# A change to a kernel

A Trainium2 kernel in raw Bass. Each change is traced through the code before it is run; then its result is given, and at the end why.

## The inputs

From the reference program:

~~~python
kernel_name = 'mk_xattn_ffn_d1_seqx_r8_3afa29'
~~~

The reference program's inputs, by name, type and shape:

~~~text
x: float32 [4, 256, 256]
itok_BxS_13_99985: int32 [4, 256]
ctx_2048: float32 [4, 256, 256]
L0_ffn_sw1: float32 [341, 256]
L0_ffn_sw2: float32 [256, 341]
L0_ffn_sw3: float32 [341, 256]
L0_ffn_ew1: float32 [8, 341, 256]
L0_ffn_ew2: float32 [8, 256, 341]
L0_ffn_ew3: float32 [8, 341, 256]
L0_ffn_wr: float32 [8, 256]
~~~

## The kernel

This version passes the check below. Parts that the changes do not touch are left out, as marked.

~~~python
from collections import namedtuple
from contextlib import ExitStack
import concourse.bass as bass
from concourse import mybir
P = 128
T = 1024
D = 256
KD = D // P
TT = T // P
CE = 4
VOCAB = 12500
VSTEP = VOCAB // CE
E = 8
TOPK = 2
H = D * 4 // 3
HP = H + H % 2
NHC = -(-H // P)
HC = [min(c * P, H - P) for c in range(NHC)]
# ... lines 19 to 25 stand in the diff
UNITS = KD + 1
UNIT_AT = [u * U1 for u in range(UNITS)] + [KD * U1 + NHC * D]
BIG = 3.0e38
# ... lines 29 to 31 left out
i32 = mybir.dt.int32
u32 = mybir.dt.uint32
ALU = mybir.AluOpType
ACT = mybir.ActivationFunctionType
AX = mybir.AxisListType.X
Tile = namedtuple("Tile", "n p before")
def tile(g, c):
    return Tile(g * 2 + c, c % 2, g + c // 2)
def build(nc, x_d, ids_d, ctx_d, w13_d, w2_d, wr_d, out_d):
    es = ExitStack()
    with es:
        def sb(name, shape, dt=fp32):
            return es.enter_context(nc.sbuf_tensor(name, shape, dt))
        def sem(name):
            return es.enter_context(nc.semaphore(name))
        x2_dram = nc.dram_tensor("x2_rows", (T, D), fp32).ap()
        h2_dram = nc.dram_tensor("h2_rows", (T, D), fp32).ap()
        ctx_hi = sb("ctx_hi", [P, KD, CE * D], f32r)
        ctx_lo = sb("ctx_lo", [P, KD, CE * D], f32r)
        w13_hi = sb("w13_hi", [P, E + 1, KD * U1], f32r)
        w13_lo = sb("w13_lo", [P, E + 1, KD * U1], f32r)
        w2_hi = sb("w2_hi", [P, E + 1, NHC * D], f32r)
        w2_lo = sb("w2_lo", [P, E + 1, NHC * D], f32r)
        stage = sb("stage", [P, UNIT_AT[-1]])
        wr_sb = sb("wr_sb", [P, KD, E])
        rows = sb("rows", [P, 2, D])
        normed = sb("normed", [P, 2, D])
        inT_hi = sb("inT_hi", [P, 2, D], f32r)
        inT_lo = sb("inT_lo", [P, 2, D], f32r)
# ... lines 61 to 78 left out
        ids = sb("ids", [P, TT], i32)
        idf = sb("idf", [P, TT])
        ge = sb("ge", [P, CE + 1, TT])
# ... lines 82 to 102 stand in the diff
        ssum = sb("ssum", [P, TT])
        tp = sb("tp", [P, TOPK, TT])
        gate = sb("gate", [P, TOPK, TT])
        tpx = sb("tpx", [P, TOPK, TT, E])
        cmpk = sb("cmpk", [P, E, TT])
        ntl = sb("ntl", [P, E])
# ... lines 109 to 125 stand in the diff
        dst = sb("dst", [P, RT], u32)
        sgate = sb("sgate", [P, RT])
        ps = es.enter_context(nc.psum_tensor("ps", [P, 8, 512], fp32))
        ps_in = ps[:, 0, :]
        ps_up = [ps[:, 1:3, :], ps[:, 3:5, :]]
        ps_y4 = ps[:, 3:5, :]
# ... lines 132 to 137 stand in the diff
        s_ones, s_iota = sem("ones_made"), sem("iota_made")
        s_const, s_eye, s_pad = sem("constants"), sem("matrices_made"), sem("pads_zeroed")
        s_unit = [sem(f"unit_loaded{u}") for u in range(UNITS)]
        s_uhi, s_ulo = sem("unit_hi_done"), sem("unit_lo_done")
        s_idf, s_ge, s_mine = sem("idf"), sem("ge"), sem("mine")
        s_x = [sem("x_loaded0"), sem("x_loaded1")]
        s_xres = [sem(f"x_residual_loaded{b}") for b in range(NX)]
        s_var1, s_var2 = sem("var1"), sem("var2")
        s_pick0, s_pickp, s_x2p = sem("picked0"), sem("picked_part"), sem("x2_part")
        s_st1, s_mv1, s_rs, s_n1 = sem("stats1"), sem("mv1"), sem("rstd"), sem("normed1")
        s_A1, s_hi1, s_lo1 = sem("in_transposed1"), sem("inT_hi1"), sem("inT_lo1")
        s_B1, s_pick, s_silu1, s_hid1 = sem("up1"), sem("picked"), sem("silu1"), sem("hid1")
        s_C1, s_hhi1, s_hlo1 = sem("hid_transposed1"), sem("hidT_hi1"), sem("hidT_lo1")
        s_D1, s_acc1, s_x2 = sem("down1"), sem("x2_partial"), sem("x2_ready")
        s_st2, s_mv2, s_h2 = sem("stats2"), sem("mv2"), sem("h2_ready")
        s_E1, s_h2T, s_F1, s_lg = sem("h2_transposed"), sem("h2T_copied"), sem("logits"), sem("logits_copied")
        s_x2st = [sem(f"x2_stored{b}") for b in range(NX)]
        s_h2st = [sem("h2_stored0"), sem("h2_stored1")]
        s_rows = [sem("rows_loaded0"), sem("rows_loaded1")]
        s_res = [sem("residual_loaded0"), sem("residual_loaded1")]
        s_gath = [sem("rows_gathered0"), sem("rows_gathered1")]
        s_A, s_hi, s_lo = sem("in_transposed"), sem("inT_hi_done"), sem("inT_lo_done")
        s_B, s_silu, s_hid = sem("up_done"), sem("silu_done"), sem("hid_done")
        s_C, s_hhi, s_hlo = sem("hid_transposed"), sem("hidT_hi_done"), sem("hidT_lo_done")
        s_D, s_y = sem("down_done"), sem("y_ready")
        s_init = [sem("sums_started0"), sem("sums_started1")]
        s_spare = sem("spare_rows_written")
# ... lines 165 to 173 stand in the diff
            return part_[0][:, e, u * U1:(u + 1) * U1] if u < KD else part_[1][:, e, :]
        def pipeline(eng, first, lo, hi, end, count, step):
            def peeled(i):
                def at(k):
                    n = i + k
                    return Tile(n, n % 2, n // 2) if 0 <= n < count else None
                step(at)
            for i in range(first, lo):
                peeled(i)
            if hi > lo:
                with eng.Fori(lo // 2, hi // 2) as g:
                    for c in (0, 1):
                        step(lambda k: tile(g, c + k))
            for i in range(hi, end):
                peeled(i)
        HI, LO = (w13_hi, w2_hi), (w13_lo, w2_lo)
        @block.sync
        def _(sp):
            def load_expert(e):
                for u in range(UNITS):
                    if e > 0:
                        sp.wait_ge(s_ulo, (e - 1) * UNITS + u + 1)
                    if u < KD:
                        to = stage[:, UNIT_AT[u]:UNIT_AT[u + 1]].rearrange("p (a h) -> p a h", a=2)
                        sp.dma_start(to[:, :, 0:H], w13_d[e, u * P:(u + 1) * P, :, :]).then_inc(s_unit[u], 16)
                    else:
                        to = stage[:, UNIT_AT[u]:UNIT_AT[u + 1]].rearrange("p (c d) -> p c d", c=NHC)
                        full = w2_d[e, 0:(NHC - 1) * P, :].rearrange("(c p) d -> p c d", p=P)
                        sp.dma_start(to[:, 0:NHC - 1, :], full).then_inc(s_unit[u], 16)
                        sp.dma_start(to[P - LAST:P, NHC - 1, :], w2_d[e, (NHC - 1) * P:H, :]).then_inc(s_unit[u], 16)
            def load_rows(j):
                sp.dma_start(rows[:, j.p, :], h2_dram[bass.ts(j.n, P), :]).then_inc(s_rows[j.p], 16)
            raw = stage[:, 0:KD * CE * D].rearrange("p (k n) -> p k n", k=KD)
            sp.dma_start(rows[:, 0, :], x_d[0:P, :]).then_inc(s_x[0], 16)
# ... lines 208 to 210 left out
            sp.dma_start(rows[:, 1, :], x_d[P:2 * P, :]).then_inc(s_x[1], 16)
            for n in range(NX):
                sp.dma_start(x2[:, n, :], x_d[bass.ts(n, P), :]).then_inc(s_xres[n], 16)
# ... lines 214 to 225 stand in the diff
                if at(2):
                    sp.wait_ge(s_A, at(0).n + 1)
                    load_rows(at(2))
                if j := at(-2):
                    sp.wait_ge(s_y, j.n + 1)
                    sp.dma_start(out_d[bass.ts(j.n, P), :], y_sb[:, j.p, :]).then_inc(s_init[j.p], 16)
                    if at(0):
# ... lines 233 to 240 left out
            sp.wait_ge(s_added, 16 * RT)
        @block.gpsimd
        def _(pool):
            pool.memset(ones[:, :], 1.0).then_inc(s_ones, 1)
            one = dict(allow_small_or_imprecise_dtypes=True)
            pool.iota(iota[:, :], [[1, P]], base=0, channel_multiplier=0, **one).then_inc(s_iota, 1)
            pool.iota(part[:, :], [[1, 1]], base=0, channel_multiplier=1, **one).then_inc(s_iota, 1)
# ... lines 248 to 263 stand in the diff
                    pool.wait_ge(s_ctxlo, CE)
                    pads = stage[:, 0:KD * U1].rearrange("p (m h) -> p m h", h=HP)[:, :, H:HP]
                    pool.memset(pads, 0.0).then_inc(s_pad, 1)
                    pool.memset(stage[0:P - LAST, UNIT_AT[-1] - D:], 0.0).then_inc(s_pad, 1)
# ... lines 268 to 270 left out
                if 1 in cols:
                    pool.wait_ge(s_var1, i + 3)
# ... lines 273 to 285 stand in the diff
                    n = r + 2
                    pool.wait_ge(s_A, n + TT - 1)
                    pool.indirect_dma_start(out=rows[:, n % 2, :], out_offset=None, in_=h2_dram,
                                            in_offset=bass.IndirectOffsetOnAxis(ap=src[:, n:n + 1], axis=0),
                                            ).then_inc(s_gath[n % 2], 16)
                if r - 3 >= 0:
# ... lines 292 to 299 left out
                    pool.indirect_dma_start(out=out_d, in_=y_sb[:, n % 2, :], in_offset=None,
                                            out_offset=bass.IndirectOffsetOnAxis(ap=dst[:, n:n + 1], axis=0),
                                            compute_op=ALU.add).then_inc(s_added, 16)
        @block.scalar
        def _(act):
            def load_x(t):
                act.dma_start(rows[:, t % 2, :], x_d[bass.ts(t, P), :]).then_inc(s_x[t % 2], 16)
            def high(n):
                e, u = divmod(n, UNITS)
                act.wait_ge(s_unit[u], (16 if u < KD else 32) * (e + 1))
                act.activation(unit(u, HI, e), stage[:, UNIT_AT[u]:UNIT_AT[u + 1]], ACT.Copy).then_inc(s_uhi, 1)
# ... lines 311 to 314 left out
            def ctx_high(e):
                cols = slice(e * D, (e + 1) * D)
                act.wait_ge(s_ctx[e], 16)
                act.activation(ctx_hi[:, :, cols], raw[:, :, cols], ACT.Copy).then_inc(s_ctxhi, 1)
            for e in range(CE // 2):
                ctx_high(e)
            def ffn(at):
                if j := at(0):
                    act.wait_ge(s_B, j.n + 1)
                    if not (isinstance(j.n, int) and j.n == 0):
                        act.wait_ge(s_hid, j.n)
                    act.activation(silu[:, :], ps_up[j.p][:, 0, 0:HP], ACT.Silu).then_inc(s_silu, 1)
                if j := at(1):
                    act.wait_ge(s_A, j.n + 1)
                    act.activation(inT_hi[:, j.p, :], ps_in[:, 0:D], ACT.Copy).then_inc(s_hi, 1)
                if j := at(-1):
                    act.wait_ge(s_C, j.n + 1)
                    act.activation(hidT_hi[:, j.p, :], ps_hid[:, 0:NHC * P], ACT.Copy).then_inc(s_hhi, 1)
            for i in range(-1, TT + 3):
                a, b, c, e = i + 1, i, i - 1, i - 3
# ... lines 335 to 340 stand in the diff
                    act.dma_start(x2_dram[bass.ts(e, P), :], x2[:, e % NX, :]).then_inc(s_x2st[e % NX], 16)
                if NX <= b - 1 < TT:
                    act.wait_ge(s_x2st[(b - 1) % NX], 16 * ((b - 1) // NX))
                    act.dma_start(x2[:, (b - 1) % NX, :], x_d[bass.ts(b - 1, P), :]).then_inc(s_xres[(b - 1) % NX], 16)
                if 0 <= i - 1 <= E:
                    high(i * UNITS - 1)
                if 0 <= b < TT:
# ... lines 348 to 350 left out
                    act.activation(picked[:, :], ps_up[0][:, 0, 0:D], ACT.Copy,
                                   scale=mine[:, b, 0:1]).then_inc(s_pick0, 1)
                if 0 <= a < TT:
                    act.wait_ge(s_A1, a + 1)
                    act.activation(inT_hi[:, a % 2, :], ps_in[:, 0:D], ACT.Copy).then_inc(s_hi1, 1)
                    if a == 0:
                        for e_ in range(CE // 2, CE):
# ... lines 358 to 365 stand in the diff
                        act.wait_ge(s_F1, e)
                    act.activation(h2T[:, :], ps_y[:, 0:D], ACT.Copy).then_inc(s_h2T, 1)
                if i == 0:
                    act.wait_ge(s_pad, 2)
                if 0 <= i <= E:
                    high(i * UNITS)
                if 0 <= b < TT:
                    act.wait_ge(s_pick, b + 1)
                    act.activation(silu[:, 0:D], picked[:, :], ACT.Silu).then_inc(s_silu1, 1)
# ... lines 375 to 384 stand in the diff
            def link(ins):
                steps[0] += 1
                ins.then_inc(s_dv, 1)
                dve.wait_ge(s_dv, steps[0])
            def stats1(n):
                p = n % 2
                dve.wait_ge(s_x[p], 16 * (n // 2 + 1))
                dve.bn_stats(stats[:, p, :], rows[:, p, :]).then_inc(s_st1, 1)
# ... lines 393 to 397 left out
                dve.tensor_scalar(var[:, p, 1:2], mv[:, p, 1:2], EPS, None, ALU.add).then_inc(s_var1, 1)
                yield
            def stats_h2(n):
# ... lines 401 to 408 left out
                dve.tensor_scalar(var[:, p, 0:1], mv2[:, p, 1:2], EPS, None, ALU.add).then_inc(s_var2, 1)
                yield
            def norm1(n):
# ... lines 412 to 415 left out
                dve.tensor_scalar(normed[:, p, :], rows[:, p, :], mv[:, p, 0:1], rstd[:, p, 1:2], ALU.subtract,
                                  ALU.mult).then_inc(s_n1, 1)
            def norm_h2(n):
# ... lines 419 to 422 left out
                dve.tensor_scalar(h2[:, p, :], x2[:, n % NX, :], mv2[:, p, 0:1], rstd[:, p, 0:1], ALU.subtract,
                                  ALU.mult).then_inc(s_h2, 1)
# ... lines 425 to 432 left out
            dve.tensor_scalar(below[:, :], iota[:, :], part[:, 0:1], None, ALU.is_gt).then_inc(s_eye, 1)
# ... lines 434 to 436 left out
            for e in range(1, CE):
                last = dve.tensor_scalar(ge[:, e, :], idf[:, :], float(e * VSTEP), None, ALU.is_ge)
# ... lines 439 to 444 left out
            def ctx_low(e):
                cols = slice(e * D, (e + 1) * D)
                dve.wait_ge(s_ctxhi, e + 1)
                dve.tensor_tensor(ctx_lo[:, :, cols], raw[:, :, cols], ctx_hi[:, :, cols].bitcast(fp32),
                                  ALU.subtract).then_inc(s_ctxlo, 1)
# ... lines 450 to 453 left out
            def pick(out, src4, n, start, done_part, done):
                for e in range(start, CE):
                    at_ = src4[:, e // 2, (e % 2) * D:(e % 2 + 1) * D]
# ... lines 457 to 465 left out
            def ffn(at, shared=None):
                if j := at(1):
                    dve.wait_ge(s_hi, j.n + 1)
                    dve.tensor_tensor(inT_lo[:, j.p, :], ps_in[:, 0:D], inT_hi[:, j.p, :].bitcast(fp32),
                                      ALU.subtract).then_inc(s_lo, 1)
                if j := at(-1):
                    dve.wait_ge(s_hhi, j.n + 1)
                    dve.tensor_tensor(hidT_lo[:, j.p, :], ps_hid[:, 0:NHC * P], hidT_hi[:, j.p, :].bitcast(fp32),
                                      ALU.subtract).then_inc(s_hlo, 1)
                if j := at(0):
                    dve.wait_ge(s_silu, j.n + 1)
                    dve.tensor_tensor(hid[:, j.p, 0:HP], silu[:, :], ps_up[j.p][:, 1, 0:HP], ALU.mult).then_inc(s_hid, 1)
                if j := at(-2):
                    dve.wait_ge(s_D, j.n + 1)
                    if shared:
                        dve.wait_ge(s_res[j.p], 16 * (j.before + 1))
                        if j.n >= 2:
                            dve.wait_ge(s_init[j.p], 16 * j.before)
                        dve.tensor_tensor(y_sb[:, j.p, :], ps_y[:, 0:D], x2[:, j.p, :], ALU.add).then_inc(s_y, 1)
                    else:
                        r = j.n - TT
                        if isinstance(r, int) and r < 2:
                            dve.wait_ge(s_init[j.p], 16 * (TT // 2))
                        else:
# ... lines 490 to 501 stand in the diff
                in_turn(pick(picked[:, :], ps_up[0], b, 1, s_pickp, s_pick) if 0 <= b < TT else (),
                        stats_h2(d) if 0 <= d < TT else ())
                if 0 <= a < TT:
                    dve.wait_ge(s_hi1, a + 1)
                    dve.tensor_tensor(inT_lo[:, a % 2, :], ps_in[:, 0:D], inT_hi[:, a % 2, :].bitcast(fp32),
                                      ALU.subtract).then_inc(s_lo1, 1)
# ... lines 508 to 511 left out
                if 0 <= b < TT:
                    dve.wait_ge(s_silu1, b + 1)
                    dve.tensor_tensor(hid[:, b % 2, 0:D], silu[:, 0:D], picked[:, :], ALU.mult).then_inc(s_hid1, 1)
                if 0 <= d < TT:
# ... lines 516 to 523 stand in the diff
            def wide(x, shape):
                return x.to_broadcast(shape)
            def all_e(x):
# ... lines 527 to 546 stand in the diff
                link(dve.reciprocal(ssum[:, :], ssum[:, :]))
                link(dve.tensor_tensor(sm[:, :, :], sm[:, :, :], all_e(ssum[:, :]), ALU.mult))
            def gates2():
                for k in range(TOPK):
                    last = dve.tensor_tensor(tpx[:, k, :, :], sm[:, :, :], oh[:, k, :, :], ALU.mult)
                link(last)
                link(dve.tensor_reduce(tp[:, :, :], tpx[:, :, :, :], AX, ALU.add))
                link(dve.tensor_tensor(ssum[:, :], tp[:, 0, :], tp[:, 1, :], ALU.add))
                link(dve.reciprocal(ssum[:, :], ssum[:, :]))
                link(dve.tensor_tensor(gate[:, :, :], tp[:, :, :], ssum[:, :].unsqueeze(1).to_broadcast([P, TOPK, TT]),
                                       ALU.mult))
            def bases():
                dve.wait_ge(s_rank, 1)
                count = ps_r[:, TT * E:(TT + 1) * E]
# ... lines 561 to 611 stand in the diff
                    return Tile(n, n % 2, n // 2) if 0 <= n < NT else None
                ffn(at, shared=i - 2 < TT)
                for turn in turns.get(i, []):
                    turn()
            pipeline(dve, TT + 2, TT + 4, NT - 1, NT + 2, NT, ffn)
        @block.tensor
        def _(pe):
            def products(out, terms, done):
                n = len(terms) * 3
                q = 0
                for (ah, al), (bh, bl) in terms:
                    for a, b in ((ah, bh), (ah, bl), (al, bh)):
                        last = pe.matmul(out, a, b, start=q == 0, stop=q == n - 1)
                        q += 1
                if done is not None:
                    last.then_inc(done, 1)
            def transposes(out, of, starts, done):
                for c, at_ in enumerate(starts):
                    last = pe.transpose(out[:, c * P:(c + 1) * P], of[:, at_:at_ + P], ident[:, :])
                last.then_inc(done, 1)
            def both(hi, lo, p, k):
                return hi[:, p, k * P:(k + 1) * P], lo[:, p, k * P:(k + 1) * P]
            def four(out, hi, lo, p, done, first=False):
                for b in range(2):
# ... lines 636 to 638 left out
                    terms = [(both(hi, lo, p, k), (ctx_hi[:, k, cols], ctx_lo[:, k, cols])) for k in range(KD)]
                    products(out[:, b, :], terms, done if b else None)
            def layer1(i):
                a, b, c, d, e, f = i + 1, i, i - 1, i - 1, i - 3, i - 4
                if 0 <= c < TT:
                    pe.wait_ge(s_hid1, c + 1)
# ... lines 645 to 650 stand in the diff
                        pe.wait_ge(s_pick, b)
                    four(ps_up[0], inT_hi, inT_lo, b % 2, s_B1, first=b == 0)
                if 0 <= a < TT:
                    pe.wait_ge(s_n1, a + 1)
                    if a:
                        pe.wait_ge(s_lo1, a)
                    transposes(ps_in, normed[:, a % 2, :], range(0, D, P), s_A1)
                if 0 <= e < TT:
                    pe.wait_ge(s_h2, e + 1)
                    if e:
                        pe.wait_ge(s_h2T, e)
                    transposes(ps_y, h2[:, e % 2, :], range(0, D, P), s_E1)
                if 0 <= f < TT:
                    if f == 0:
                        pe.wait_ge(s_wr, 16)
                    else:
                        pe.wait_ge(s_lg, f)
                    pe.wait_ge(s_h2T, f + 1)
                    for k in range(KD):
# ... lines 670 to 675 stand in the diff
                        pe.wait_ge(s_x2, d)
                    four(ps_y4, hidT_hi, hidT_lo, d % 2, s_D1)
            def rank():
                pe.wait_ge(s_taken, 1)
                pe.wait_ge(s_lg, TT)
                out = ps_r[:, 0:(TT + 1) * E].rearrange("p (t e) -> p t e", e=E)
                pe.matmul(out, below[:, :], taken[:, :, :], start=True, stop=False)
                for t in range(TT):
                    n = TT - t
                    last = pe.matmul(out[:, t + 1:, :], ones[:, :],
# ... lines 686 to 699 stand in the diff
                return pe.value_load(te[0:1, bass.ds(j.n - TT, 1)], min_val=1, max_val=E)
            def rows_ready(j):
                if isinstance(j.n, int) and j.n < TT:
                    pe.wait_ge(s_rows[j.p], 16 * (j.before + 1))
# ... lines 704 to 717 stand in the diff
                        pe.wait_ge(s_hlo, j.n)
                    transposes(ps_hid, hid[:, j.p, :], HC, s_C)
                if j := at(-2):
                    pe.wait_ge(s_hlo, j.n + 1)
                    if not (isinstance(j.n, int) and j.n == 0):
                        pe.wait_ge(s_y, j.n)
                    terms = [(both(hidT_hi, hidT_lo, j.p, c),
# ... lines 725 to 762 stand in the diff
                ffn(at)
            pipeline(pe, TT + 2, TT + 2, TT + 2, NT + 2, NT, ffn)
# ... lines 765 to 790 left out
~~~

## The check

Each version is built for the chip and then run in the instruction-level simulator with its race detector on. The run must end, and the outputs must be finite and agree with the reference within bounds. A version can fail by a data race, a semaphore race, a deadlock, NaN or inf, wrong values, a read of memory that it has not written, or a refusal by the build. The simulator fills memory that was never written with NaN and refuses most reads of bytes that still belong to an earlier tile.

## Change 1, to the kernel above

~~~diff
--- before.py
+++ after.py
@@ -19,7 +19,7 @@
 LAST = H - (NHC - 1) * P
 RT = (TOPK * T + E * (P - 1)) // P
 NT = TT + RT
-WARM = (32, 16)
+WARM = (32, 16, 24)
 NX = 3
 EPS = 1e-5
 U1 = 2 * HP
@@ -82,21 +82,18 @@
         mine = sb("mine", [P, TT, CE])
         iota = sb("iota", [P, P])
         part = sb("part", [P, 1])
-        trash = sb("trash", [P, 1])
-        ntrash = sb("ntrash", [P, 1])
-        tok1 = sb("tok1", [P, TT])
+        spare = sb("spare", [P, 1])
+        nspare = sb("nspare", [P, 1])
+        tile1 = sb("tile1", [P, TT])
         k128 = sb("k128", [P, E, TT])
-        rev = sb("rev", [P, E])
         ident = sb("ident", [P, P])
         below = sb("below", [P, P], bf16)
         ones = sb("ones", [P, P], bf16)
         ones8 = sb("ones8", [P, E])
         lg = sb("lg", [P, TT, E])
-        lgx = sb("lgx", [P, TT, E])
-        m = sb("m", [P, TOPK, TT])
-        eq = sb("eq", [P, TT, E])
-        wq = sb("wq", [P, TT, E])
-        best = sb("best", [P, TT])
+        top8 = sb("top8", [P, TT, E])
+        top8_at = sb("top8_at", [P, TT, E], u32)
+        chosen = sb("chosen", [P, TOPK, TT])
         oh = sb("oh", [P, TOPK, TT, E])
         taken = sb("taken", [P, TT + 1, E], bf16)
         sm = sb("sm", [P, TT, E])
@@ -109,17 +106,25 @@
         fend = sb("fend", [P, E])
         base = sb("base", [P, E])
         slot_e = sb("slot_e", [P, TT, E])
-        pos = sb("pos", [P, TOPK, TT])
-        posi = sb("posi", [P, TOPK * TT], i32)
+        pos = sb("pos", [P, TOPK, TT], i32)
         loi = sb("loi", [P, TOPK * TT], i32)
         hii = sb("hii", [P, TOPK * TT], i32)
         lof = sb("lof", [P, TOPK * TT])
-        hif = sb("hif", [P, TOPK * TT])
+        gpart = sb("gpart", [P, 2, TOPK * TT], bf16)
+        grest = sb("grest", [P, 2, TOPK * TT])
+        tok = sb("tok", [P, RT])
         cmpj = sb("cmpj", [P, RT, E])
         tef = sb("tef", [P, RT])
         te = sb("te", [P, RT], i32)
-        vals = stage[:, 0:TOPK * TT * 2 * RT].rearrange("p (c v r) -> p c v r", c=TOPK * TT, v=2)
-        looh = ctx_hi[:, :, :].rearrange("p k (c n) -> p (k c) n", n=P)
+        C = TOPK * TT
+        cuts, at_ = [], 0
+        for n in (C * P, C * RT, C * 2 * RT, C * 3 * RT):
+            cuts.append(stage[:, :].bitcast(bf16)[:, at_:at_ + n])
+            at_ += n
+        place1h = cuts[0].rearrange("p (c n) -> p c n", n=P)
+        tile1h = cuts[1].rearrange("p (c r) -> p c r", c=C)
+        tokens = cuts[2].rearrange("p (c v r) -> p c v r", c=C, v=2)
+        gates3 = cuts[3].rearrange("p (c v r) -> p c v r", c=C, v=3)
         used = sb("used", [P, RT])
         off = sb("off", [P, RT])
         src = sb("src", [P, RT], u32)
@@ -132,6 +137,8 @@
         ps_hid = ps[:, 5, :]
         ps_y = ps[:, 6, :]
         ps_r = ps[:, 7, :]
+        inv_tok = ps[:, 7, 128:128 + 2 * RT].rearrange("p (v r) -> p v r", v=2)
+        inv_gate = ps[:, 7, 256:256 + 3 * RT].rearrange("p (v r) -> p v r", v=3)
         s_ctx = [sem(f"ctx_loaded{e}") for e in range(CE)]
         s_wr, s_ids = sem("wr_loaded"), sem("ids_loaded")
         s_ctxhi, s_ctxlo = sem("ctx_hi_done"), sem("ctx_lo_done")
@@ -165,9 +172,10 @@
         s_added = sem("sum_added")
         s_dv = sem("vector_routing_step")
         s_taken, s_rank, s_te = sem("taken"), sem("ranked"), sem("tile_experts")
+        s_max8, s_at8 = sem("top8"), sem("top8_at")
         s_sm, s_exp = sem("softmax_shifted"), sem("softmax_exp")
-        s_lof = sem("places_known")
-        s_vals, s_looh, s_inv = sem("vals"), sem("lo_onehot"), sem("lo_onehot_used")
+        s_place1h, s_tokens, s_gates3 = sem("place_onehots"), sem("tokens_laid_out"), sem("gates_laid_out")
+        s_inv, s_invg = sem("slot_tokens_summed"), sem("slot_gates_summed")
         s_slots = sem("slots_ready")
         block = es.enter_context(nc.Block())
         def unit(u, part_, e):
@@ -214,12 +222,13 @@
             sp.dma_start(wr_sb[:, :, :], wr_d.rearrange("(k p) e -> p k e", p=P)).then_inc(s_wr, 16)
             sp.dma_start(out_d[T:T + P, :], x_d[0:P, :]).then_inc(s_spare, 16)
             sp.wait_ge(s_ctxlo, CE)
-            for e in range(E + 1):
+            for e in range(E):
                 load_expert(e)
             sp.wait_ge(s_n1, TT)
             for p in (0, 1):
                 sp.wait_ge(s_h2st[p], 16)
                 load_rows(Tile(p, p, 0))
+            load_expert(E)
             def load_residual(j):
                 sp.dma_start(x2[:, j.p, :], x2_dram[bass.ts(j.n, P), :]).then_inc(s_res[j.p], 16)
             def shared(at):
@@ -248,16 +257,17 @@
             pool.memset(minus_half[:, :], -0.5).then_inc(s_const, 1)
             pool.memset(ones8[:, :], 1.0).then_inc(s_const, 1)
             pool.memset(taken[:, TT, :], 0.0).then_inc(s_const, 1)
-            pool.iota(trash[:, :], [[1, 1]], base=T, channel_multiplier=1, **one).then_inc(s_const, 1)
-            pool.iota(ntrash[:, :], [[1, 1]], base=-(T + 1), channel_multiplier=-1, **one).then_inc(s_const, 1)
-            pool.iota(tok1[:, :], [[P, TT]], base=1, channel_multiplier=1, **one).then_inc(s_const, 1)
+            pool.iota(spare[:, :], [[1, 1]], base=T + P, channel_multiplier=1, **one).then_inc(s_const, 1)
+            pool.iota(nspare[:, :], [[1, 1]], base=-(T + P), channel_multiplier=-1, **one).then_inc(s_const, 1)
+            pool.iota(tile1[:, :], [[1, TT]], base=1, channel_multiplier=0, **one).then_inc(s_const, 1)
             pool.iota(k128[:, :, :], [[0, E], [P, TT]], base=0, channel_multiplier=0, **one).then_inc(s_const, 1)
-            pool.iota(rev[:, :], [[-1, E]], base=E, channel_multiplier=0, **one).then_inc(s_const, 1)
+            pool.memset(base[:, 0:1], 0.0).then_inc(s_const, 1)
             def low(n):
                 e, u = divmod(n, UNITS)
                 pool.wait_ge(s_uhi, n + 1)
                 pool.tensor_tensor(unit(u, LO, e), stage[:, UNIT_AT[u]:UNIT_AT[u + 1]],
                                    unit(u, HI, e).bitcast(fp32), ALU.subtract).then_inc(s_ulo, 1)
+            last_lows = {E: [E * UNITS], E + 1: range(E * UNITS + 1, (E + 1) * UNITS)}
             pool.wait_ge(s_const, 1)
             for i in range(-2, TT + 2):
                 if i == 0:
@@ -273,13 +283,8 @@
                 cut = slice(cols[0], cols[-1] + 1)
                 pool.tensor_tensor(rstd[:, i % 2, cut], var[:, i % 2, cut], minus_half[:, 0:len(cols)],
                                    ALU.pow).then_inc(s_rs, 1)
-                if 0 <= i <= E:
-                    for u in range(UNITS):
-                        low(i * UNITS + u)
-            pool.wait_ge(s_lof, 1)
-            for c in range(TOPK * TT):
-                pool.tensor_scalar(looh[:, c, :], iota[:, :], lof[:, c:c + 1], None,
-                                   ALU.is_equal).then_inc(s_looh, 1)
+                for n in range(i * UNITS, (i + 1) * UNITS) if 0 <= i < E else last_lows.get(i, ()):
+                    low(n)
             pool.wait_ge(s_slots, 2)
             for r in range(-2, RT + 3):
                 if r + 2 < RT:
@@ -335,6 +340,8 @@
                 if 0 <= c < TT:
                     act.wait_ge(s_C1, c + 1)
                     act.activation(hidT_hi[:, c % 2, 0:D], ps_hid[:, 0:D], ACT.Copy).then_inc(s_hhi1, 1)
+                if i == TT:
+                    ffn(lambda k: Tile(0, 0, 0) if k == 1 else None)
                 if 0 <= e < TT:
                     act.wait_ge(s_h2, e + 1)
                     act.dma_start(h2_dram[bass.ts(e, P), :], h2[:, e % 2, :]).then_inc(s_h2st[e % 2], 16)
@@ -358,8 +365,6 @@
                             ctx_high(e_)
                     if a + 2 < TT:
                         load_x(a + 2)
-                if i == TT + 2:
-                    ffn(lambda k: Tile(0, 0, 0) if k == 1 else None)
                 if 0 <= e < TT:
                     act.wait_ge(s_E1, e + 1)
                     if e:
@@ -375,10 +380,11 @@
                 if 0 <= i <= E:
                     for u in range(1, UNITS - 1):
                         high(i * UNITS + u)
+            pipeline(act, 0, 2, 2, 2, NT, ffn)
             act.wait_ge(s_sm, 1)
             act.activation(sm[:, :, :], sm[:, :, :], ACT.Exp).then_inc(s_exp, 1)
             act.activation(warm[:, :], part[:, :], ACT.Silu)
-            pipeline(act, 0, 2, NT - 1, NT + 1, NT, ffn)
+            pipeline(act, 2, 2, NT - 1, NT + 1, NT, ffn)
         @block.vector
         def _(dve):
             steps = [0]
@@ -490,12 +496,20 @@
                             dve.wait_ge(s_added, 16 * (r - 1))
                         dve.tensor_scalar(y_sb[:, j.p, :], ps_y[:, 0:D], sgate[:, bass.ds(r, 1)], None,
                                           ALU.mult).then_inc(s_y, 1)
-            for i in range(-1, TT + 4):
+            for i in range(-1, TT + 6):
                 a, b, c, d, n = i + 1, i, i - 1, i - 2, i + 2
+                if 0 <= i - 6 < TT:
+                    dve.wait_ge(s_max8, i - 5)
+                    dve.max_index(top8_at[:, i - 6, :], top8[:, i - 6, :], lg[:, i - 6, :]).then_inc(s_at8, 1)
+                if 0 <= i - 5 < TT:
+                    dve.wait_ge(s_lg, i - 4)
+                    dve.max(top8[:, i - 5, :], lg[:, i - 5, :]).then_inc(s_max8, 1)
                 if 0 <= c < TT:
                     dve.wait_ge(s_hhi1, c + 1)
                     dve.tensor_tensor(hidT_lo[:, c % 2, 0:D], ps_hid[:, 0:D], hidT_hi[:, c % 2, 0:D].bitcast(fp32),
                                       ALU.subtract).then_inc(s_hlo1, 1)
+                if i == TT:
+                    ffn(lambda k: Tile(0, 0, 0) if k == 1 else None)
                 in_turn(down(d) if 0 <= d < TT else (), stats1(n) if 2 <= n < TT and i >= 0 else ())
                 if 0 <= b < TT:
                     dve.wait_ge(s_pick0, b + 1)
@@ -516,8 +530,6 @@
                     norm_h2(d)
                 if 0 <= n < TT:
                     norm1(n)
-                if i == TT + 1:
-                    ffn(lambda k: Tile(0, 0, 0) if k == 1 else None)
                 if 0 <= i - 4 < TT:
                     dve.wait_ge(s_F1, i - 3)
                     dve.tensor_copy(lg[:, i - 4, :], ps_r[:, 0:E]).then_inc(s_lg, 1)
@@ -527,20 +539,16 @@
                 return x.unsqueeze(2).to_broadcast([P, TT, E])
             def over_t(x):
                 return x.unsqueeze(1).to_broadcast([P, TT, E])
-            def top(k, of):
-                link(dve.tensor_reduce(m[:, k, :], of[:, :, :], AX, ALU.max))
-                link(dve.tensor_tensor(eq[:, :, :], of[:, :, :], all_e(m[:, k, :]), ALU.is_equal))
-                link(dve.tensor_tensor(wq[:, :, :], eq[:, :, :], over_t(rev[:, :]), ALU.mult))
-                link(dve.tensor_reduce(best[:, :], wq[:, :, :], AX, ALU.max))
-                link(dve.tensor_tensor(oh[:, k, :, :], wq[:, :, :], all_e(best[:, :]), ALU.is_equal))
             def choose():
                 dve.wait_ge(s_const, N_CONST)
-                dve.wait_ge(s_lg, TT)
-                top(0, lg)
-                link(dve.scalar_tensor_tensor(lgx[:, :, :], oh[:, 0, :, :], -BIG, lg[:, :, :], ALU.mult, ALU.add))
-                dve.tensor_tensor(sm[:, :, :], lg[:, :, :], all_e(m[:, 0, :]), ALU.subtract).then_inc(s_sm, 1)
-                top(1, lgx)
+                dve.wait_ge(s_at8, TT)
+                link(dve.tensor_copy(chosen[:, :, :], top8_at[:, :, 0:TOPK].rearrange("p t k -> p k t")))
+                link(dve.tensor_tensor(oh[:, :, :, :].rearrange("p k t e -> p (k t) e"),
+                                       chosen[:, :, :].rearrange("p k t -> p (k t)").unsqueeze(2).to_broadcast([P, C, E]),
+                                       iota[:, 0:E].unsqueeze(1).to_broadcast([P, C, E]), ALU.is_equal))
                 dve.tensor_tensor(taken[:, 0:TT, :], oh[:, 0, :, :], oh[:, 1, :, :], ALU.add).then_inc(s_taken, 1)
+                dve.tensor_tensor(sm[:, :, :], lg[:, :, :], top8[:, :, 0:1].to_broadcast([P, TT, E]),
+                                  ALU.subtract).then_inc(s_sm, 1)
             def gates():
                 dve.wait_ge(s_exp, 1)
                 link(dve.tensor_reduce(ssum[:, :], sm[:, :, :], AX, ALU.add))
@@ -561,51 +569,63 @@
                 link(dve.tensor_tensor(cmpk[:, :, :], count.unsqueeze(2).to_broadcast([P, E, TT]), k128[:, :, :],
                                        ALU.is_gt))
                 link(dve.tensor_reduce(ntl[:, :], cmpk[:, :, :], AX, ALU.add))
-                link(dve.tensor_tensor_scan(fend[:, :], ones8[:, :], ntl[:, :], 0.0, ALU.mult, ALU.add))
-                link(dve.tensor_tensor(base[:, :], fend[:, :], ntl[:, :], ALU.subtract))
-                link(dve.tensor_scalar(base[:, :], base[:, :], float(P), None, ALU.mult))
+                link(dve.tensor_tensor_scan(base[:, 1:E], ones8[:, 1:E], ntl[:, 0:E - 1], 0.0, ALU.mult, ALU.add))
             def places():
                 rank = ps_r[:, 0:TT * E].rearrange("p (t e) -> p t e", t=TT)
-                link(dve.tensor_tensor(slot_e[:, :, :], rank, over_t(base[:, :]), ALU.add))
+                link(dve.scalar_tensor_tensor(slot_e[:, :, :], over_t(base[:, :]), float(P), rank, ALU.mult, ALU.add))
                 link(dve.tensor_tensor(tpx[:, :, :, :], oh[:, :, :, :],
                                        slot_e[:, :, :].unsqueeze(1).to_broadcast([P, TOPK, TT, E]), ALU.mult))
                 link(dve.tensor_reduce(pos[:, :, :], tpx[:, :, :, :], AX, ALU.add))
-                link(dve.tensor_copy(posi[:, :], pos[:, :, :].rearrange("p k t -> p (k t)")))
-                dve.tensor_scalar(loi[:, :], posi[:, :], P - 1, None, ALU.bitwise_and)
-                link(dve.tensor_scalar(hii[:, :], posi[:, :], P.bit_length() - 1, None, ALU.logical_shift_right))
-                dve.tensor_copy(lof[:, :], loi[:, :])
-                last = dve.tensor_copy(hif[:, :], hii[:, :])
-                last.then_inc(s_lof, 1)
-                dve.wait_ge(s_lof, 1)
+                posi = pos[:, :, :].rearrange("p k t -> p (k t)")
+                dve.tensor_scalar(loi[:, :], posi, P - 1, None, ALU.bitwise_and)
+                link(dve.tensor_scalar(hii[:, :], posi, P.bit_length() - 1, None, ALU.logical_shift_right))
+                link(dve.tensor_copy(lof[:, :], loi[:, :]))
+            def place_onehots():
+                dve.wait_ge(s_ulo, (E + 1) * UNITS)
+                dve.tensor_tensor(place1h, lof[:, :].unsqueeze(2).to_broadcast([P, C, P]),
+                                  iota[:, :].unsqueeze(1).to_broadcast([P, C, P]), ALU.is_equal).then_inc(s_place1h, 1)
+            def token_lists():
+                link(dve.tensor_copy(lof[:, :], hii[:, :]))
+                link(dve.tensor_tensor(tile1h, lof[:, :].unsqueeze(2).to_broadcast([P, C, RT]),
+                                       iota[:, 0:RT].unsqueeze(1).to_broadcast([P, C, RT]), ALU.is_equal))
+                for k in range(TOPK):
+                    dve.tensor_tensor(tokens[:, k * TT:(k + 1) * TT, 0, :], tile1h[:, k * TT:(k + 1) * TT, :],
+                                      tile1[:, :].unsqueeze(2).to_broadcast([P, TT, RT]), ALU.mult)
+                dve.tensor_scalar(tokens[:, :, 1, :], tile1h, part[:, 0:1], None, ALU.mult).then_inc(s_tokens, 1)
             def tile_experts():
+                link(dve.tensor_tensor(fend[:, :], base[:, :], ntl[:, :], ALU.add))
                 link(dve.tensor_tensor(cmpj[:, :, :], fend[:, :].unsqueeze(1).to_broadcast([P, RT, E]),
                                        iota[:, 0:RT].unsqueeze(2).to_broadcast([P, RT, E]), ALU.is_le))
                 link(dve.tensor_reduce(tef[:, :], cmpj[:, :, :], AX, ALU.add))
                 dve.tensor_scalar(te[:, :], tef[:, :], float(E - 1), 1.0, ALU.min, ALU.add).then_inc(s_te, 1)
-            def lists():
-                C = TOPK * TT
-                dve.wait_ge(s_ulo, (E + 1) * UNITS)
-                link(dve.tensor_tensor(vals[:, :, 1, :], hif[:, :].unsqueeze(2).to_broadcast([P, C, RT]),
-                                       iota[:, 0:RT].unsqueeze(1).to_broadcast([P, C, RT]), ALU.is_equal))
-                for k in range(TOPK):
-                    last = dve.tensor_tensor(vals[:, k * TT:(k + 1) * TT, 0, :], vals[:, k * TT:(k + 1) * TT, 1, :],
-                                             tok1[:, :].unsqueeze(2).to_broadcast([P, TT, RT]), ALU.mult)
-                link(last)
-                dve.tensor_tensor(vals[:, :, 1, :], vals[:, :, 1, :],
-                                  gate[:, :, :].rearrange("p k t -> p (k t)").unsqueeze(2).to_broadcast([P, C, RT]),
-                                  ALU.mult).then_inc(s_vals, 1)
             def slots():
-                C = TOPK * TT
-                dve.wait_ge(s_inv, C)
-                tok = ps_r[:, 128:128 + RT]
-                dve.tensor_scalar(src[:, :], tok, -1.0, 0.0, ALU.add, ALU.max).then_inc(s_slots, 1)
-                link(dve.tensor_scalar(used[:, :], tok, 1.0, None, ALU.min))
-                link(dve.tensor_scalar(off[:, :], used[:, :], ntrash[:, 0:1], trash[:, 0:1], ALU.mult, ALU.add))
-                dve.tensor_tensor(dst[:, :], tok, off[:, :], ALU.add).then_inc(s_slots, 1)
-                link(dve.tensor_copy(sgate[:, :], ps_r[:, 128 + RT:128 + 2 * RT]))
+                dve.wait_ge(s_inv, 1)
+                tile_of, place_of = inv_tok[:, 0, :], inv_tok[:, 1, :]
+                dve.tensor_scalar(used[:, :], tile_of, 1.0, None, ALU.min)
+                link(dve.tensor_scalar(tok[:, :], place_of, -float(P), None, ALU.add))
+                link(dve.scalar_tensor_tensor(tok[:, :], tile_of, float(P), tok[:, :], ALU.mult, ALU.add))
+                dve.tensor_scalar(src[:, :], tok[:, :], 0.0, None, ALU.max).then_inc(s_slots, 1)
+                link(dve.tensor_scalar(off[:, :], used[:, :], nspare[:, 0:1], spare[:, 0:1], ALU.mult, ALU.add))
+                dve.tensor_tensor(dst[:, :], tok[:, :], off[:, :], ALU.add).then_inc(s_slots, 1)
+            def split_gates():
+                g = gate[:, :, :].rearrange("p k t -> p (k t)")
+                link(dve.tensor_copy(gpart[:, 0, :], g))
+                link(dve.tensor_tensor(grest[:, 0, :], g, gpart[:, 0, :], ALU.subtract))
+                link(dve.tensor_copy(gpart[:, 1, :], grest[:, 0, :]))
+                link(dve.tensor_tensor(grest[:, 1, :], grest[:, 0, :], gpart[:, 1, :], ALU.subtract))
+            def gate_lists():
+                for v, of in enumerate((gpart[:, 0, :], gpart[:, 1, :], grest[:, 1, :])):
+                    last = dve.tensor_tensor(gates3[:, :, v, :], tile1h, of.unsqueeze(2).to_broadcast([P, C, RT]),
+                                             ALU.mult)
+                last.then_inc(s_gates3, 1)
+            def slot_gates():
+                dve.wait_ge(s_invg, 1)
+                link(dve.tensor_copy(sgate[:, :], inv_gate[:, 2, :]))
+                link(dve.tensor_tensor(sgate[:, :], sgate[:, :], inv_gate[:, 1, :], ALU.add))
+                link(dve.tensor_tensor(sgate[:, :], sgate[:, :], inv_gate[:, 0, :], ALU.add))
             choose()
-            bases()
-            turns = {0: [places, gates], 1: [gates2, lists], 2: [tile_experts], 3: [slots]}
+            turns = {1: [bases, places], 2: [place_onehots], 3: [token_lists], 4: [slots, gates], 5: [tile_experts, gates2],
+                     6: [split_gates, gate_lists], 8: [slot_gates]}
             for i in range(0, TT + 2):
                 def at(k, i=i):
                     n = i + k
@@ -645,6 +665,8 @@
                     if c:
                         pe.wait_ge(s_hlo1, c)
                     transposes(ps_hid, hid[:, c % 2, :], range(0, D, P), s_C1)
+                if i == TT:
+                    rows_in(Tile(0, 0, 0))
                 if 0 <= b < TT:
                     pe.wait_ge(s_lo1, b + 1)
                     if b:
@@ -670,6 +692,10 @@
                         last = pe.matmul(ps_r[:, 0:E], h2T[:, k * P:(k + 1) * P], wr_sb[:, k, :], start=k == 0,
                                          stop=k == KD - 1)
                     last.then_inc(s_F1, 1)
+                if i == TT:
+                    pe.wait_ge(s_ulo, UNITS)
+                    pe.wait_ge(s_pick, TT)
+                    up(Tile(0, 0, 0))
                 if 0 <= d < TT:
                     pe.wait_ge(s_hlo1, d + 1)
                     if d:
@@ -686,14 +712,17 @@
                                      taken[:, t, :].unsqueeze(1).to_broadcast([P, n, E]),
                                      start=False, stop=t == TT - 1)
                 last.then_inc(s_rank, 1)
-            def invert():
-                C = TOPK * TT
-                pe.wait_ge(s_vals, 1)
+            def invert(out, lists):
                 for c in range(C):
-                    pe.wait_ge(s_looh, c + 1)
-                    pe.matmul(ps_r[:, 128:128 + 2 * RT], looh[:, c, :].bitcast(fp32),
-                              vals[:, c, :, :].rearrange("p v r -> p (v r)"),
-                              start=c == 0, stop=c == C - 1).then_inc(s_inv, 1)
+                    last = pe.matmul(out, place1h[:, c, :], lists[:, c, :, :], start=c == 0, stop=c == C - 1)
+                return last
+            def invert_tokens():
+                pe.wait_ge(s_place1h, 1)
+                pe.wait_ge(s_tokens, 1)
+                invert(inv_tok, tokens).then_inc(s_inv, 1)
+            def invert_gates():
+                pe.wait_ge(s_gates3, 1)
+                invert(inv_gate, gates3).then_inc(s_invg, 1)
             def expert(j):
                 if isinstance(j.n, int) and j.n < TT:
                     return 0
@@ -704,14 +733,25 @@
                 else:
                     pe.wait_ge(s_gath[j.p], 16 * (j.before - TT // 2 + 1))
             experts = {}
+            def rows_in(j):
+                experts[j.n] = expert(j)
+                rows_ready(j)
+                if j.n > 0:
+                    pe.wait_ge(s_lo, j.n)
+                transposes(ps_in, rows[:, j.p, :], range(0, D, P), s_A)
+            def up(j):
+                pe.wait_ge(s_lo, j.n + 1)
+                if j.n >= 2:
+                    pe.wait_ge(s_hid, j.n - 1)
+                e = experts[j.n]
+                for half in range(2):
+                    terms = [(both(inT_hi, inT_lo, j.p, k),
+                              tuple(w[:, e, k * U1 + half * HP:k * U1 + (half + 1) * HP] for w in (w13_hi, w13_lo)))
+                             for k in range(KD)]
+                    products(ps_up[j.p][:, half, 0:HP], terms, s_B if half else None)
             def ffn(at):
-                if at(1):
-                    experts[at(1).n] = expert(at(1))
                 if j := at(1):
-                    rows_ready(j)
-                    if not (isinstance(j.n, int) and j.n == 0):
-                        pe.wait_ge(s_lo, j.n)
-                    transposes(ps_in, rows[:, j.p, :], range(0, D, P), s_A)
+                    rows_in(j)
                 if j := at(-1):
                     pe.wait_ge(s_hid, j.n + 1)
                     if not (isinstance(j.n, int) and j.n == 0):
@@ -725,38 +765,26 @@
                               tuple(w[:, experts[j.n], c * D:(c + 1) * D] for w in (w2_hi, w2_lo))) for c in range(NHC)]
                     products(ps_y[:, 0:D], terms, s_D)
                 if j := at(1):
-                    pe.wait_ge(s_lo, j.n + 1)
-                    if not (isinstance(j.n, int) and j.n < 2):
-                        pe.wait_ge(s_hid, j.n - 1)
-                    for half in range(2):
-                        terms = [(both(inT_hi, inT_lo, j.p, k),
-                                  tuple(w[:, experts[j.n], k * U1 + half * HP:k * U1 + (half + 1) * HP] for w in (w13_hi, w13_lo)))
-                                 for k in range(KD)]
-                        products(ps_up[j.p][:, half, 0:HP], terms, s_B if half else None)
+                    up(j)
             def warm_up(n):
                 for _ in range(n):
                     pe.matmul(ps_r[:, 0:P], ones[:, :], ones[:, :], start=True, stop=True)
             pe.wait_ge(s_ones, 1)
             warm_up(WARM[0])
             pe.wait_ge(s_eye, 1)
-            for i in range(-1, TT + 2):
-                if i == 0:
-                    warm_up(WARM[1])
+            for i in range(-1, TT + 4):
+                if i in (0, 1):
+                    warm_up(WARM[i + 1])
                 layer1(i)
-            pe.wait_ge(s_ulo, UNITS)
-            pe.wait_ge(s_pick, TT)
-            ffn(lambda k: Tile(0, 0, 0) if k == 1 else None)
-            layer1(TT + 2)
-            layer1(TT + 3)
-            rank()
+            turns = {1: rank, 4: invert_tokens, 7: invert_gates}
             for i in range(0, TT + 2):
                 def at(k, i=i):
                     n = i + k
                     return Tile(n, n % 2, n // 2) if 0 <= n < NT else None
                 if i == 0:
                     pe.wait_ge(s_x2, TT)
-                if i == 4:
-                    invert()
+                if i in turns:
+                    turns[i]()
                 if i == TT - 1:
                     pe.wait_ge(s_te, 1)
                     pe.wait_ge(s_ulo, (E + 1) * UNITS)
~~~

### Trace

1. The hunks in order:
- `WARM` gains a third entry.
- SBUF: the `top` scratch goes; `top8`, `top8_at` (u32), `chosen`, `gpart`, `grest` and `tok` come; `pos` becomes i32; four bf16 cuts are laid over `stage`.
- PSUM: `inv_tok` and `inv_gate` are in bank 7. The semaphores `s_max8`, `s_at8`, `s_place1h`, `s_tokens`, `s_gates3`, `s_invg` are added.
- SP loads expert 8 after the first `load_rows`.
- Pool: constants are renamed, the last lows are spread out, the `looh` loop is removed.
- ACT: the first `ffn` moves to `i == TT`, and Exp comes after two pipeline trips.
- DVE: `max`/`max_index` are added, routing is rewritten into `turns`.
- PE: `rows_in`/`up` are split out, `layer1` runs to 11, `rank` and two inversions become turns.

2. Sizes. T=1024, TT=8, E=8, so RT = 3064//128 = 23, NT = 31, C = 16. H=341, HP=342, U1=684, NHC=3, so `stage` has 1368+768 = 2136 fp32, or 4272 bf16. The cuts take 2048+368+736+1104 = 4256, which fits. Bank 7: `inv_tok` is columns 128..173, `inv_gate` 256..324, rank 0..71, all separate and below 512.

3. Constants. Do the `s_const` increments still reach `N_CONST`? Five printed items before (`trash`, `ntrash`, `tok1`, `k128`, `rev`), five after (`spare`, `nspare`, `tile1`, `k128`, `base[:, 0:1]`). The count holds, and `choose` waits for all before `base[:, 0:1]` is read.

4. SP order. Can loading rows before expert 8 deadlock? `load_expert(7)` needs `s_ulo` 21, from Pool at i=6. `s_n1` 8 comes from `norm1(7)` at DVE i=5. Expert 8 then needs `s_ulo` 22..24, from Pool i=7. Pool i=8 does `low(24)`, needing `s_uhi` 25, which ACT gives by `high(24)` at i=8; i=9 does 25 and 26, after ACT's `high(25)` at i=8 and `high(26)` at i=9. Pool's rstd work at i=8 precedes `low(24)`. No cycle.

5. First FFN tile at i=8. PE runs the C transposes (`s_hid1` 8), then `rows_in(Tile 0)`. Is `ps_in` free? PE waited `s_lo1` 8 at i=7, after both readers of tile 7. Is `inT_hi[:, 0]` free for ACT? It waits `s_A` 1; the last reader was `four` at i=6, and matmuls complete in program order. DVE's ffn at i=8 waits `s_hi` 1, before `down(6)`; PE's `up` needs `s_lo` 1 and `s_pick` 8 (DVE i=7). PE's `s_x2` 7 wait follows `up`, and DVE reaches `down(6)` after `s_lo`. It advances.

6. Does `if j.n >= 2` in `up`, or `j.n > 0` in `rows_in`, meet a register value? The PE pipeline call is `TT + 2, TT + 2, TT + 2`, so `hi > lo` is false and every n is a Python integer.

7. Buffers at FFN start. `ps_up[0]` was released by `s_pick` 8. `up(1)` writes banks 3-4 after `s_x2` TT. `silu` is rewritten by ACT at `ffn(0)`; its last reader finished before `s_C1` 8, which ACT waited at i=8. Closed.

8. Top-2. `max` for t runs at i=t+5 after `s_lg` t+1, the copy having been issued at i=t+4. `max_index` runs at t+6 after `s_max8`. The last is i=13, inside `range(-1, TT + 6)`. Rows are 8 wide. `choose` waits `s_at8` 8; `oh` reads `chosen` after a link; `taken` and `sm` read linked or waited data. ACT waits `s_sm` after ffn 0 and 1, while DVE signals it before its loop.

9. Bases. Scan of `ntl[0..6]` into `base[1..7]` gives exclusive prefix counts in tiles; times P plus rank gives the slot. `fend = base + ntl` matches the old inclusive sum. Each new `scalar_tensor_tensor` has one PSUM tensor, within the Trainium skill's PSUM page rule that a VectorE instruction takes at most one.

10. `pos` is now i32, straight from `tensor_reduce` with add over fp32. Values are below 2944, exact in fp32, and the output is 4 bytes wide, so no precision is lost. Would a low-precision guard of the builder refuse it? The printed lines do not show one that treats a 4-byte integer as low precision, and the Trainium skill does not say. This remains a residual risk.

11. Turn order. PE rank at i=1 needs `s_taken`, given before DVE's loop; DVE `bases` waits `s_rank` at turn 1. DVE turn 2 waits `s_ulo` 27, which frees all of `stage`. PE turn 4 needs `s_tokens` from DVE turn 3; DVE `ffn(3)` needs only PE through `ffn(3)`. DVE turn 4 waits `s_inv`. PE turn 7 needs `s_gates3` from turn 6; DVE turn 8 waits `s_invg`. `s_te` from turn 5 meets PE at i=7. No cycle.

12. Race on `lof`? `place_onehots` reads it at turn 2, and `token_lists` overwrites it at turn 3, both on VectorE. The Trainium skill's VectorE page warns about read-after-write; here it is write after read on a strict FIFO whose next op starts once the pipe drains. `hii` was linked before its read. `loi` and `used` are unlinked, but a later linked op on the same FIFO follows each before its read. Closed.

13. Bank 7. `invert_tokens` starts after `s_tokens`, behind all reads of rank. `invert_gates` starts after `s_gates3`, behind `slots`' PSUM reads on DVE. `start` clears bits only, and no group stays open across another. `warm_up(24)` at i=1 precedes the first F product at i=4.

14. Values. Used slot: (t+1)·128 + p − 128 = t·128+p, offset 0. Empty slot: −128, src clamps to 0, dst = −128 + 1152 + p = 1024+p, inside the spare rows. Tile numbers to 8 and places to 127 are exact in bf16. The gate is split into three bf16 parts, the last residue rounded, close to fp32, and summed small to large. `sgate` is ready at turn 8, before r=0 is used at i=10.

15. Weighing: no failing step was met. The riskiest new accesses are the bf16 cuts over `stage`, closed by `dve.wait_ge(s_ulo, (E + 1) * UNITS)`. What remains is a build guard on the i32 reduce. The forecast is a pass.

Verdict before the run: it passes the check (chance of passing: 77 in 100).

### Result

The version was refused by the build.

~~~text
ValueError: Not accumulating in float32! This might be a precision bug. Fix or silence `with nc.allow_low_precision(reason=...):`
  line 816, in kernel: build(nc, *aps, out)
  line 388, in build: @block.vector
  line 635, in _: turn()
  line 578, in places: link(dve.tensor_reduce(pos[:, :, :], tpx[:, :, :, :], AX, ALU.add))
~~~

## Trying a fix

Step 10 named this fault as its residual risk: the message's line 578, in `places`, is the add reduce into the i32 `pos`, refused as not accumulating in float32. The sum needs an fp32 output, then a linked copy to i32. No other printed reduce has a non-fp32 output.

~~~diff
--- before.py
+++ after.py
@@ -107,4 +107,5 @@
         base = sb("base", [P, E])
         slot_e = sb("slot_e", [P, TT, E])
+        posf = sb("posf", [P, TOPK, TT])
         pos = sb("pos", [P, TOPK, TT], i32)
         loi = sb("loi", [P, TOPK * TT], i32)
@@ -576,5 +577,6 @@
                 link(dve.tensor_tensor(tpx[:, :, :, :], oh[:, :, :, :],
                                        slot_e[:, :, :].unsqueeze(1).to_broadcast([P, TOPK, TT, E]), ALU.mult))
-                link(dve.tensor_reduce(pos[:, :, :], tpx[:, :, :, :], AX, ALU.add))
+                link(dve.tensor_reduce(posf[:, :, :], tpx[:, :, :, :], AX, ALU.add))
+                link(dve.tensor_copy(pos[:, :, :], posf[:, :, :]))
                 posi = pos[:, :, :].rearrange("p k t -> p (k t)")
                 dve.tensor_scalar(loi[:, :], posi, P - 1, None, ALU.bitwise_and)
~~~

The reduce now writes fp32, and the linked copy converts whole numbers below 2944 exactly before the bit operations read `pos`. `link` counts its own step, so no wait elsewhere changes. `posf` adds 64 bytes per partition, less than the removed routing scratch leaves free. The remaining risk is a second fault that the build refusal hid, in the bf16 lists over `stage`, `max_index`, or the new order of turns; the trace found none there. Chance of passing: 79 in 100.

The patched version failed with a data race.

~~~text
RaceCondition: Single-core race (core 0)
WRITE(lof) without proper synchronization with prior op READ(lof) which is DVE instruction #206, but this WRITE is only synchronized with DVE instructions through #205.
Prior Instruction I-1210 : DVE TensorTensor wait:S[unit_lo_done]>=27 out=[dt.bfloat16@stage_set:[[4272, 128], [1, 2048]]] in=[dt.float32@lof_set:[[16, 128], [1, 16], [0, 128]], dt.float32@iota_set:[[128, 128], [0, 16], [1, 128]]] op=AluOpType.is_equal  update:S[place_onehots]++1
Current Instruction I-1220 : DVE TensorCopy out=[dt.float32@lof_set:[[16, 128], [1, 16]]] in=[dt.int32@hii_set:[[16, 128], [1, 16]]]  update:S[vector_routing_step]++1
~~~

### A second try, on top of the first

The first fault is gone: the build accepts the version, and a data race that the refusal hid now shows. In `place_onehots`, instruction I-1210 reads `lof` and increments `s_place1h`; the message numbers it DVE instruction #206. `token_lists` then overwrites `lof` from `hii` (I-1220), ordered only through #205. Change 1 brought in this reuse of `lof`. Step 12 closed it by queue order, which the race detector does not accept here: this read needs a wait that covers it, or an explicit drain, before the overwrite. The read already signals `s_place1h`, so a DVE wait for 1 before the copy supplies the order; a second tile would also do but costs space. The other printed rewrites of routing tiles by VectorE, such as `ssum`, `tpx`, `tok` and `sgate`, have a linked step in between.

~~~diff
--- before.py
+++ after.py
@@ -588,4 +588,5 @@
                                   iota[:, :].unsqueeze(1).to_broadcast([P, C, P]), ALU.is_equal).then_inc(s_place1h, 1)
             def token_lists():
+                dve.wait_ge(s_place1h, 1)
                 link(dve.tensor_copy(lof[:, :], hii[:, :]))
                 link(dve.tensor_tensor(tile1h, lof[:, :].unsqueeze(2).to_broadcast([P, C, RT]),
~~~

The wait puts the completion of the read in `place_onehots` before the write of `lof`. Turn 2 always issues that read before turn 3, so the wait cannot deadlock, and `s_place1h` has a single increment, which leaves the tensor engine's wait unchanged. Later turns, the token and gate inversions and the slot values, may not have been executed yet. A further race or wrong value there is the remaining risk, though every printed reuse checked is ordered. Chance of passing: 82 in 100.

The patched version passed the check.

The run confirms that the patched version builds and passes, though it was not run on a chip. The patch cures both faults for the check. It gives up the direct i32 reduction, which now takes a linked copy of its own, and adds two waits on the vector queue, the link's and the one on `s_place1h`. A second tile for the tile numbers, in place of the reused `lof`, was another way to mend the race. The first edit was never in a passing run by itself.

## Why change 1 failed

The rule of the build comes from the message: an add reduction goes to float32 unless it stands under `nc.allow_low_precision`. It goes by dtype, not by the range of the values. Before the change `pos` had the default type of `sb`, and a separate `tensor_copy` into `posi` did the conversion.

The run of the first try brought out a second rule. To the race detector, queue order on the vector engine does not order an overwrite after an earlier read; a wait that covers the read's completion, or an explicit drain, must stand between them. Turn 2 has no `link` after its read, and the overwrite is the first instruction of turn 3. The waits that `ffn(3)` performs in between do not count that read's completion.

Before the change `lof` and `hif` were separate tiles, so `lof` was written once and no such overwrite existed.

In the patched version the reduction writes float32 with no `allow_low_precision` added, and the wait counts the increment which the read itself makes. The values were harmless throughout: every slot is below RT * P = 2944, exact in fp32 and in int32.

On a chip. The build refuses this version, so no program exists and nothing reaches a chip.

The trace in hindsight. Step 10 reached the exact line and let it go. It put width and exactness in place of the dtype, although the diff turns the output of an `ALU.add` reduction to `i32` while deleting the separate `tensor_copy` into `posi`. That pairing was the visible sign of the risk before the run; the guard itself became known only from the message. Step 15 named the guard as what remains, yet called the cuts over `stage` the riskiest new accesses.

Step 12 asked the right question about `lof` and answered "Closed." from the strict FIFO. The check as stated fails any data race found by the detector, and the printed code already links dependent vector steps on the same queue. The missing `link` or wait between the read in `place_onehots` and the write in `token_lists` could be seen. For `loi` and `used` the step named a later linked op before each read; for `lof` there was none.

Step 3 lists only five `s_const` increments on each side; its hunk prints three more as unchanged lines, and the equality of five and five is what matters.

To carry over. When a change gives an add reduction an integer output to save a conversion, check the output dtype against the builder's float32 accumulation guard, even where every value is exactly representable. When it reuses a tile to save space, look for a wait that covers the last read before the overwrite, also where both are on one engine.
